# A change to a kernel

A Trainium2 kernel in raw Bass. Each change is traced through the code before it is run; then its result is given, and at the end why.

## The inputs

From the reference program:

~~~python
kernel_name = 'mk_decoder_postln_d1_seqx_r8_e1b203'
~~~

The reference program's inputs, by name, type and shape:

~~~text
x: float32 [1, 1024, 128]
ctx_1024: float32 [1, 6404, 128]
mask_SxS2_ik0: int32 [1024, 6404]
L0_attn_Wq: float32 [128, 128]
L0_attn_bq: float32 [128]
L0_attn_Wk: float32 [128, 8]
L0_attn_bk: float32 [8]
L0_attn_Wv: float32 [128, 8]
L0_attn_bv: float32 [8]
L0_attn_Wo: float32 [128, 128]
L0_attn_bo: float32 [128]
L0_xattn_Wq: float32 [128, 128]
L0_xattn_bq: float32 [128]
L0_xattn_Wk: float32 [128, 128]
L0_xattn_bk: float32 [128]
L0_xattn_Wv: float32 [128, 128]
L0_xattn_bv: float32 [128]
L0_xattn_Wo: float32 [128, 128]
L0_xattn_bo: float32 [128]
L0_ffn_router_w: float32 [8, 128]
L0_ffn_router_b: float32 [8]
L0_ffn_expert_w: float32 [8, 128, 128]
L0_ffn_expert_b: float32 [8, 128]
~~~

## The kernel

This version passes the check below. Parts that the changes do not touch are left out, as marked.

~~~python
from contextlib import ExitStack
import concourse.bass as bass
from concourse import mybir
F32 = mybir.dt.float32
F32R = mybir.dt.float32r
BF16 = mybir.dt.bfloat16
I32 = mybir.dt.int32
U32 = mybir.dt.uint32
U8 = mybir.dt.uint8
ALU = mybir.AluOpType
ACT = mybir.ActivationFunctionType
AX = mybir.AxisListType
ds = bass.ds
P = 128
D = 128
Q = 1024
QT = Q // P
# ... lines 18 to 20 left out
KEYS = 6404
KS, KC = 1024, 256
SBLK, CBLK = KS // P, KC // P
NBLK = SBLK + CBLK
NP = -(-(KEYS - KS) // KC)
KPAD = KS + NP * KC
FRONT = KPAD - KEYS
NB = KPAD // P
KUSE = KS + KC
CHUNKS = KPAD // KC
HALFT = KPAD // 2
PROD = 4 * DH
# ... lines 33 to 37 left out
UNITS = 16
SELF_U = 8
RU = 10
SRU = 8
# ... lines 42 to 47 left out
LOWEST = -3.0e38
# ... lines 49 to 84 left out
RT_AT, ST_AT = ring(rt_order, 2), ring(st_order, 3)
FREED = {"rt": ("rt_free", 0), "mrow": ("mrow_free", 1), "mk": ("mk_done", 1),
         "st": ("st_free", 0), "mcol": ("mexp", 1), "mv": ("mv_done", 1)}
# ... lines 88 to 98 left out
def decoder_layer(nc, t, out):
    ctx = ExitStack()
    with ctx:
# ... lines 102 to 109 left out
        x = sb("x", [P, QT, D])
# ... lines 111 to 141 left out
        Vs = sb("Vs", [P, QT, VW])
# ... lines 143 to 145 left out
        mxs = sb("mxs", [P, 2, 2, QT])
        mxc = sb("mxc", [P, 2, 2 + NP, QT])
        finx = sb("finx", [P, QT])
# ... lines 149 to 157 left out
        down = sb("down", [P, NP])
        steer = sb("steer", [1, 2], I32)
        sc1 = sb("sc1", [P, 8])
        stat = sb("stat", [P, QT, 6])
        mv = sb("mv", [P, QT, 2])
        rstd, shift = sb("rstd", [P, QT]), sb("shift", [P, 4])
        lg = sb("lg", [P, 6, QT, E])
        rsm = sb("rsm", [P, 4, QT])
# ... lines 166 to 170 left out
        maskI = [big[:, k * HALFT:(k + 1) * HALFT] for k in range(2)]
        dead8 = big[:, m0:m0 + HALFT // 4].bitcast(U8)
        acc8 = big[:, m0 + HALFT // 4:m0 + 3 * HALFT // 4].bitcast(U8)
        acc = big[:, m0 + 3 * HALFT // 4:m0 + 3 * HALFT // 4 + KPAD // 2].bitcast(BF16)
        kx_hi = big[:, 0:KUSE].bitcast(F32R)
        kx_lo = big[:, KUSE:2 * KUSE].bitcast(F32)
        s0_ = 2 * KUSE
        cdead, cpart, penr = (big[:, s0_ + k * KC:s0_ + (k + 1) * KC].bitcast(F32) for k in range(3))
        fx = big[:, s0_ + 3 * KC:s0_ + 3 * KC + 2 * P].bitcast(F32)
        s1_ = s0_ + 3 * KC + 2 * P
        we = big[:, s1_:s1_ + E * D].bitcast(F32).rearrange("p (e o) -> p e o", e=E)
        s2_ = s1_ + E * D
        G_W = 2 * KUSE
        gint = big[:, s2_:s2_ + G_W].rearrange("p (t k) -> p t k", k=KUSE)
        grow = big[:, s2_ + G_W:s2_ + 2 * G_W].bitcast(BF16).rearrange("p (t k) -> p t k", k=KUSE)
        gcol = big[:, s2_ + 2 * G_W:s2_ + 3 * G_W].bitcast(BF16).rearrange("p (t k) -> p t k", k=KUSE)
        def experts_room(first):
            room = big[:, first:first + 7 * HALF].bitcast(F32)
            return (room[:, 0:4 * HALF].rearrange("p (t e) -> p t e", e=4 * D),
                    room[:, 4 * HALF:6 * HALF].rearrange("p (t e) -> p t e", e=2 * D),
                    room[:, 6 * HALF:7 * HALF].rearrange("p (t e) -> p t e", e=D))
        e_prod, e_two, e_sum = zip(experts_room(0), experts_room(s2_))
        vroom = Vx[:, :, :, :].rearrange("p b h w -> p (b h w)")
        qfull, qlow, qhigh = vroom[:, 0:Q], vroom[:, Q:2 * Q], vroom[:, 2 * Q:3 * Q].bitcast(F32R)
        q0z = [vroom[:, (6 + h) * HALF:(7 + h) * HALF] for h in range(DIRECT)]
        q0hi = [vroom[:, (8 + h) * HALF:(9 + h) * HALF].bitcast(F32R) for h in range(DIRECT)]
        kz, khi = vroom[:, 5 * Q:6 * Q], vroom[:, 6 * Q:7 * Q].bitcast(F32R)
        coefT = prob[0:E, 1, :]
        be_rows = [prob[:, 3 + h, 0:HALF].rearrange("p (t d) -> p t d", d=D) for h in range(2)]
        outs = prob[:, 2, :].rearrange("p (t d) -> p t d", d=D)
        qd = {a: dram(f"qd_{a}", [2, DH, HEADS, Q]) for a in "sx"}
        kd, pd = dram("kd", [HEADS, PROD, KPAD]), dram("pd", [1, KUSE])
        od = {a: dram(f"od_{a}", [UNITS, 4, 32, 256]) for a in "sx"}
        RT = [ps(f"RT{n}", [P, Q]) for n in range(2)]
        ST = [ps(f"ST{n}", [P, 512]) for n in range(3)]
        O = ps("O", [P, 512])
        sems = {n_: sem(n_) for n_ in (
            "in_xT in_w0 in_r in_w in_bo pool_step cst q_clean pen_rows bias_ready bias_moved parts_known "
            "w0_ready warm sel_made k_hi s_k_ready s_k_hi s_k_z s_k_stack s_v_ready vs_made "
            "q0_ready q0_hi q0_z q0_stack q_ready q_full q_high q_low q_out q_in0 q_in "
            "mask_in0 mask_in1 mask_used mask_added mask_counts flags steered pen_made pen_out pen_in "
            "ctx_in kd_out kd_more k_clean vx_ones kr0 kr1 kr2 kc0 kc1 vs0 vs1 mx_init x_bias bias_tile dve_chain "
            "rt_ready rt_free st_ready st_free pv mx mx_part mx_split mx_turned mx_copied max_in0 max_in1 "
            "o_copied o_in0 o_in1 o_back o_last den_in rden var std std1 xn xq_high xq_low xq_out xq_in "
            "mkv mctx mk_hi mk_ready mk_done mv_ready mv_done mrow_ready mrow_free mcol mexp mpv rows_done cols_done "
            "grow_in grow_ready gcol_in gcol_ready passed "
            "we_in shifted router_exp coef coefT bias_copied bias_in f_sum f_var f_std out0_done out_done stored").split()}
        def S(name):
            return sems[name]
        block = ctx.enter_context(nc.Block())
        def half_rows(repeated, f):
            first = (DH - PRODUCTS[f]) % DH
            return repeated.rearrange("p r d -> p (r d)")[:, first:first + 64]
        def q_part(a, f, b, j0, j1):
            r, ph = PRODUCTS[f] + 2 * b * DH, j0 // 8
            return (Qs[r:r + 2 * DH, j0:j1, :].bitcast(F32),
                    qd[a].rearrange("p d (u f) q -> (p d) u f q", f=2)
                    [:, j0 - 8 * ph:j1 - 8 * ph, f, ph * HALF:(ph + 1) * HALF])
        def tokens(ph):
            return slice(ph * HALF, (ph + 1) * HALF)
        def tiles(ph):
            return slice(4 * ph, 4 * ph + 4)
        def at(eng, value):
            return value if isinstance(value, int) else eng.snap(value)
        def wait_count(eng, semaphore, value):
            eng.wait_ge(semaphore, value)
            eng.sem_inc(S("passed"), 1)
        def chainer(eng, name):
            n_ = [0]
            def chain(ins):
                n_[0] += 1
                ins.then_inc(S(name), 1)
                eng.wait_ge(S(name), n_[0])
            return chain
        def chunk_at(eng, i):
            return eng.snap(nc.s_assert_within(eng.snap((NP - 1 - i) * KC), 0, KPAD - KS - KC))
        @block.sync
        def _(sp):
            def load(dst, src, name):
                sp.dma_start(dst, src).then_inc(S(name), 16)
            def row(name):
                return t[name].rearrange("(o f) -> o f", o=1)
            def column(name):
                return t[name].rearrange("(p o) -> p o", o=1)
            for h in range(2):
# ... lines 256 to 267 left out
            def max_rows(G):
                sp.wait_ge(S("mx_copied"), G + 1)
# ... lines 270 to 274 left out
            def o_back(a, ph, units):
# ... lines 276 to 278 left out
                if k > 1:
                    before = ("s0", "s1", "x0")[k - 2]
                    sp.wait_ge(S("rt_free"), number(RT_AT, before + " spread"))
# ... lines 282 to 297 left out
            def gather_x_queries(ph, parts=range(4)):
                if 0 not in parts:
                    for k in parts:
                        load(*q_part("x", k // 2, k % 2, 8 * ph, 8 * ph + 8), "xq_in")
                    return
                sp.wait_ge(S("pv"), 64 * (ph + 1))
# ... lines 304 to 307 left out
                for k in parts:
                    load(*q_part("x", k // 2, k % 2, 8 * ph, 8 * ph + 8), "xq_in")
            def more_keys():
                sp.wait_ge(S("steered"), 1)
                n1 = sp.snap(sp.value_load(steer[0:1, 0:1], min_val=1, max_val=NP))
# ... lines 313 to 328 left out
            for h in range(UNITS):
# ... lines 330 to 344 left out
                if h == 2:
                    load(down[:, :], row("countdown").to_broadcast([P, NP]), "in_w")
# ... lines 347 to 357 left out
                if h in (6, 7, 8):
                    if h == 6:
                        sp.wait_ge(S("rt_free"), number(RT_AT, "k"))
# ... lines 361 to 409 left out
            sp.wait_ge(S("stored"), 16 * QT)
        @block.gpsimd
        def _(pool):
# ... lines 413 to 426 left out
            g_.memset(mhalf[:, :], -0.5).then_inc(S("cst"), 1)
            g_.memset(wcol[:, 0:31], 0.0).then_inc(S("cst"), 1)
            g_.memset(wcol[:, 31:32], 1.0).then_inc(S("cst"), 1)
            g_.memset(wcol[:, 32:63], 0.0).then_inc(S("cst"), 1)
            g_.memset(Qs[:, DIRECT:8, :].bitcast(F32), 0.0).then_inc(S("q_clean"), 1)
            steps = [3]
            def step(ins):
                steps[0] += 1
                ins.then_inc(S("pool_step"), 1)
                pool.wait_ge(S("pool_step"), steps[0])
            def load_mask(m):
                q, w = m // 2, m % 2
                if m >= 2:
                    h = (m - 2) * 3 // 4
                    pool.wait_ge(S("mask_used"), m - 1)
                    if h:
                        pool.wait_ge(S(f"max_in{h % 2}"), 16 * (h // 2 + 1))
                    else:
                        pool.wait_ge(S("q_in"), 16 * 4)
                pool.dma_start(maskI[m % 2], t["mask"][q * P:(q + 1) * P, w * HALFT:(w + 1) * HALFT]) \
                    .then_inc(S(f"mask_in{m % 2}"), 16)
            def stack(o, hi, z, sign, name):
                step(g_.tensor_scalar(hi, hi.bitcast(F32), sign, None, ALU.mult))
                g_.tensor_tensor(o, hi.bitcast(F32), z, ALU.add).then_inc(S(name), 1)
            def normalise(a, ph):
                k, w = NORMS[a, ph], tiles(ph)
                pool.wait_ge(S("var"), 4 * k)
                step(g_.tensor_scalar(rstd[:, w], mv[:, w, 1], EPS, None, ALU.add))
                g_.tensor_tensor(rstd[:, w], rstd[:, w], mhalf[:, :], ALU.pow).then_inc(S("std"), 1)
                pool.wait_ge(S("std"), k)
                for q in range(4 * ph, 4 * ph + 4):
                    g_.tensor_scalar(x[:, q, :], x[:, q, :], mv[:, q, 0:1], rstd[:, q:q + 1],
                                     ALU.subtract, ALU.mult).then_inc(S("xn"), 1)
            def split_max(G):
                pool.wait_ge(S("mx"), G + 1)
                if G:
                    pool.wait_ge(S("mx_turned"), G)
                parts = finx[:, :].rearrange("p (f t) -> p f t", f=2)
                g_.tensor_copy(mxh[:, :, 0, :], parts).then_inc(S("mx_part"), 1)
# ... lines 466 to 471 stand in the diff
                    pool.wait_ge(S("xq_out"), 32 * ph)
                g_.tensor_tensor(xq_low[:, :], xq_full[:, :], xq_high[:, :].bitcast(F32), ALU.subtract) \
                    .then_inc(S("xq_low"), 1)
            def add_bias(rows, w):
                o = x[:, w, :]
                g_.tensor_tensor(o, o, rows.unsqueeze(1).to_broadcast([P, w.stop - w.start, D]), ALU.add) \
                    .then_inc(S("x_bias"), 1)
            def next_bias(ph):
                pool.wait_ge(S("st_ready"), number(ST_AT, f"s{ph} turn"))
                add_bias(bo_sum[:, :], tiles(ph))
            pool.wait_ge(S("s_k_ready"), 1)
            for m in range(2):
                load_mask(m)
            pool.wait_ge(S("s_k_z"), 2)
            pool.wait_ge(S("s_k_hi"), 2)
            pool.wait_ge(S("s_k_stack"), 1)
            stack(Kself[:, HALF:Q], khi[:, HALF:Q], kz[:, HALF:Q], rowk[:, 6:7], "s_k_stack")
            pool.wait_ge(S("q0_hi"), 2)
            pool.wait_ge(S("q0_z"), 2)
            pool.wait_ge(S("q0_stack"), 1)
            stack(Qs[:, 1, :], q0hi[1], q0z[1], rowk[:, 7:8], "q0_stack")
            for h in range(2):
                pool.wait_ge(S("q_full"), h + 1)
                pool.wait_ge(S("q_high"), h + 1)
                g_.tensor_tensor(qlow[:, tokens(h)], qfull[:, tokens(h)], qhigh[:, tokens(h)].bitcast(F32), ALU.subtract) \
                    .then_inc(S("q_low"), 1)
            for m in range(2 * QT):
                q, w = m // 2, m % 2
                if m in MAX_AHEAD:
                    split_max(MAX_AHEAD[m])
                sums = acc8[:, w * HALFT:(w + 1) * HALFT]
                pool.wait_ge(S(f"mask_in{m % 2}"), 16 * (m // 2 + 1))
                if m >= 3:
                    pool.wait_ge(S("mask_added"), m)
                g_.tensor_scalar(sums if q == 0 else dead8, maskI[m % 2].bitcast(U32), 1.0, 0.0, ALU.min, ALU.max) \
                    .then_inc(S("mask_used"), 1)
                if m in MAX_BETWEEN:
                    split_max(MAX_BETWEEN[m])
                if q:
                    pool.wait_ge(S("mask_used"), m + 1)
                    g_.tensor_tensor(sums.bitcast(I32), sums.bitcast(I32), dead8.bitcast(I32), ALU.add) \
                        .then_inc(S("mask_added"), 1)
                else:
                    pool.sem_inc(S("mask_added"), 1)
                if m in MAX_BEHIND:
                    split_max(MAX_BEHIND[m])
                if m + 2 < 2 * QT:
                    load_mask(m + 2)
                if m in (3, 4):
                    pool.wait_ge(S("parts_known"), 1)
                    g_.tensor_copy((Kr, Kc)[m - 3][:, :], rowk[:, 2:3].to_broadcast([P, KUSE])).then_inc(S("k_clean"), 1)
                if m == 5:
                    for f in range(2):
                        g_.tensor_copy(sel[:, :, f, :, :], ident[0:64, 0:64].rearrange("p (u f j) -> p j f u", f=2, j=4)
                                       [:, :, f, :].unsqueeze(3).to_broadcast([64, 4, 8, DH])).then_inc(S("sel_made"), 1)
                if m == 6:
                    pool.wait_ge(S("in_bo"), 48)
                    add_bias(bo["s"][:, :], slice(0, QT))
                if m == 7:
                    pool.wait_ge(S("in_w"), 16 * 15)
                    g_.tensor_copy(bv_wide[:, :], bv_x[:, :].to_broadcast([P, P])).then_inc(S("bias_tile"), 1)
                if m == 13:
                    pool.wait_ge(S("q_out"), 64)
                    pool.wait_ge(S("kd_out"), 64)
# ... lines 536 to 542 stand in the diff
            split_max(12)
            low_x_queries(0)
            pool.wait_ge(S("st_free"), number(ST_AT, "bias"))
            step(g_.tensor_tensor(bo_sum[:, :], bo_sum[:, :], bo["x"][:, :], ALU.add))
            next_bias(0)
            split_max(13)
            pool.wait_ge(S("steered"), 1)
            g_.tensor_scalar(penr, cdead, sc1[:, 0:1], None, ALU.mult).then_inc(S("pen_made"), 1)
            n1 = pool.snap(pool.value_load(steer[0:1, 0:1], min_val=1, max_val=NP))
            n = pool.snap(n1 + 1)
            slow = pool.snap(pool.value_load(steer[0:1, 1:2], min_val=0, max_val=1))
            def norm_work(j):
                if j == 1:
                    normalise("s", 1)
                if j == 2:
                    low_x_queries(1)
                    next_bias(1)
                if j == 9:
                    normalise("x", 0)
            def head_rows(U, f):
                return kd[2 * (U % 8) + f]
            def usual():
                def load_rows(U, part):
                    w = (slice(0, 512), slice(512, KS), slice(KS, KUSE))[part]
                    if U and part < 2:
                        pool.wait_ge(S("rt_ready"), number(RT_AT, ("row", SELF + RU * (U - 1) + (3, 7)[part])))
                    elif U:
                        pool.wait_ge(S("mrow_ready"), number(RT_AT, ("row", SELF + RU * (U - 1) + 9)))
                    for f in range(2):
                        r = PRODUCTS[f]
                        pool.dma_start(Kr[r:r + PROD, w].bitcast(F32), head_rows(U, f)[:, w]).then_inc(S(f"kr{part}"), 16)
                def load_cols(j, half):
                    w = slice(half * KUSE // 2, (half + 1) * KUSE // 2)
                    if j and half == 0:
                        pool.wait_ge(S("st_ready"), number(ST_AT, (X(j - 1, 4), 1)))
                    elif j:
                        pool.wait_ge(S("mcol"), number(ST_AT, (X(j - 1, 9), 1)))
                    for f in range(2):
                        r = PRODUCTS[f]
                        pool.dma_start(Kc[r:r + PROD, w].bitcast(F32), head_rows(j, f)[:, w]).then_inc(S(f"kc{half}"), 16)
                def stage_v(j, half):
                    w, h = slice(5 * half, 5 * half + 5), 2 * (j % 8)
                    if j and half == 0:
                        pool.wait_ge(S("pv"), PV[X(j - 1, 4)])
                    elif j:
                        pool.wait_ge(S("mpv"), CBLK * (j + 1))
                    g_.tensor_copy(vst[:, w, :, :], Vx[:, w, h:h + 2, :]).then_inc(S(f"vs{half}"), 1)
                pool.dma_start(ctxm[:, :], t["ctxT"][:, (NP - 1) * KC:NP * KC]).then_inc(S("mctx"), 16)
                load_rows(0, 0)
                load_rows(0, 1)
                split_max(14)
                load_cols(0, 0)
                stage_v(0, 0)
                split_max(15)
                pool.wait_ge(S("kd_more"), 65)
                load_rows(0, 2)
                load_cols(0, 1)
                pool.wait_ge(S("mv_done"), 2)
# ... lines 601 to 606 stand in the diff
                    if j:
                        load_cols(j, 1)
                        stage_v(j, 1)
                    if j + 2 < UNITS:
# ... lines 611 to 618 stand in the diff
                        load_rows(j + 3, 0)
            def any_keys():
                def places(i):
                    return slice(0, KS) if i is None else ds(pool.snap(i * KC + KS), KC)
                def fetch(dst, view, ph, i, count):
                    w, keys = (slice(0, KS), slice(KPAD - KS, KPAD)) if i is None else \
                        (slice(KS, KUSE), ds(chunk_at(pool, i), KC))
                    for h in range(2):
                        pool.dma_start(gint[:, :, w], t["mask"].rearrange("(t p) k -> p t k", p=P)
                                       [:, 4 * ph + 2 * h:4 * ph + 2 * h + 2, keys]).then_inc(S(view + "_in"), 16)
                        wait_count(pool, S(view + "_in"), at(pool, count * 32 + (16 * h + 16)))
                        g_.tensor_scalar(dst[:, 2 * h:2 * h + 2, w], gint[:, :, w], 0.0, None, ALU.is_equal) \
                            .then_inc(S(view + "_ready"), 1)
                        wait_count(pool, S(view + "_ready"), at(pool, count * 2 + (h + 1)))
                def rows_of(U, i, count):
                    if not isinstance(count, int):
                        wait_count(pool, S("rows_done"), count)
                    w = slice(0, KS) if i is None else slice(KS, KUSE)
                    for f in range(2):
                        r = PRODUCTS[f]
                        pool.dma_start(Kr[r:r + PROD, w].bitcast(F32), head_rows(U, f)[:, places(i)]) \
                            .then_inc(S("kr0"), 16)
                    fetch(grow, "grow", U // 8, i, count)
                def cols_of(j, i, count):
                    if not isinstance(count, int):
                        wait_count(pool, S("cols_done"), count)
                    w = slice(0, KS) if i is None else slice(KS, KUSE)
                    for f in range(2):
                        r = PRODUCTS[f]
                        pool.dma_start(Kc[r:r + PROD, w].bitcast(F32), head_rows(j, f)[:, places(i)]) \
                            .then_inc(S("kc0"), 16)
                    h = 2 * (j % 8)
                    if i is None:
                        g_.tensor_copy(vst[:, 0:SBLK, :, :], Vx[:, 0:SBLK, h:h + 2, :]).then_inc(S("vs0"), 1)
                    else:
                        g_.tensor_copy(vst[:, SBLK:NBLK, :, :], Vx[:, ds(pool.snap(i * CBLK + SBLK), CBLK), h:h + 2, :]) \
                            .then_inc(S("vs0"), 1)
                    fetch(gcol, "gcol", j // 8, i, count)
                split_max(14)
                with pool.Fori(0, n1) as i:
                    wait_count(pool, S("mkv"), pool.snap(i + 1))
                    pool.dma_start(ctxm[:, :], t["ctxT"][:, ds(chunk_at(pool, i), KC)]).then_inc(S("mctx"), 16)
                wait_count(pool, S("kd_more"), pool.snap(n1 * 64 + 1))
                wait_count(pool, S("mv_done"), n)
                rows_of(0, None, 0)
                split_max(15)
                cols_of(0, None, 0)
                for U in range(UNITS + 1):
                    j = U - 1
                    if U < UNITS:
                        with pool.Fori(0, n1) as i:
                            rows_of(U, i, pool.snap(n * U + i + 1))
                        if U + 1 < UNITS:
                            rows_of(U + 1, None, pool.snap(n * (U + 1)))
# ... lines 673 to 678 stand in the diff
                            cols_of(j, i, pool.snap(n * j + i + 1))
                        if j + 1 < UNITS:
                            cols_of(j + 1, None, pool.snap(n * (j + 1)))
            pool.wait_ge(S("st_free"), number(ST_AT, "v1"))
            before = steps[0]
            with pool.If(slow == 0):
                usual()
            with pool.Else():
                steps[0] = before
                any_keys()
            def add(o, a, b):
                step(g_.tensor_tensor(o, a, b, ALU.add))
            def upper_experts(ph, q0, q1):
                pool.wait_ge(S("st_free"), number(ST_AT, f"u{4 * ph + q1 - 1}"))
                w = slice(q0, q1)
                add(e_two[ph][:, w, :], e_prod[ph][:, w, 0:2 * D], e_prod[ph][:, w, 2 * D:4 * D])
                add(e_sum[ph][:, w, :], e_two[ph][:, w, 0:D], e_two[ph][:, w, D:2 * D])
            pool.wait_ge(S("o_copied"), 2 * UNITS)
            for q in range(2, 4):
                pool.dma_start(aTr[P - DH - 64 * (1 - q // 2):P - 64 * (1 - q // 2), (q % 2) * 256:(q % 2 + 1) * 256],
                               osb[32 * q:32 * q + DH, 1, :]).then_inc(S("o_last"), 16)
            upper_experts(0, 0, 2)
            pool.wait_ge(S("st_free"), number(ST_AT, "b0"))
            pool.wait_ge(S("f_sum"), 4 * 4)
            add(x[:, 0:4, :], x[:, 0:4, :], be_rows[0])
            upper_experts(0, 2, 4)
            pool.wait_ge(S("xn"), 16)
            g_.tensor_tensor(x[:, 0:4, :], x[:, 0:4, :], e_sum[0][:, :, :], ALU.add).then_inc(S("bias_in"), 1)
            pool.wait_ge(S("f_var"), 4)
            step(g_.tensor_scalar(rstd[:, 0:4], mv[:, 0:4, 1], EPS, None, ALU.add))
            step(g_.tensor_tensor(rstd[:, 0:4], rstd[:, 0:4], mhalf[:, :], ALU.pow))
            for q in range(4):
                g_.tensor_scalar(outs[:, q, :], x[:, q, :], mv[:, q, 0:1], rstd[:, q:q + 1], ALU.subtract, ALU.mult) \
                    .then_inc(S("out0_done"), 1)
            upper_experts(1, 0, 1)
            upper_experts(1, 1, 2)
            pool.sem_inc(S("bias_in"), 1)
            upper_experts(1, 2, 3)
            pool.sem_inc(S("bias_in"), 1)
        @block.vector
        def _(dve):
            v = nc.vector
            marked = [0]
            def mark(ins):
                marked[0] += 1
                ins.then_inc(S("dve_chain"), 1)
            def settle():
                dve.wait_ge(S("dve_chain"), marked[0])
            def ch(ins):
                mark(ins)
                settle()
# ... lines 730 to 742 left out
            for f in range(2):
                r = PRODUCTS[f]
                parts = ident[:, r:r + PROD].rearrange("p (a w d) -> p a w d", a=2, w=2)
                mark(v.tensor_reduce(rowc[:, f, 0:1], ident[:, r:r + 2 * DH], AX.X, ALU.add))
                mark(v.tensor_reduce(rowc[:, f, 1:2], ident[:, r + 2 * DH:r + PROD], AX.X, ALU.add))
                mark(v.tensor_tensor(rowc[:, f, 2:3], ident[:, 66 * f:66 * f + 1], ident[:, 66 * f + 33:66 * f + 34],
                                     ALU.add))
                mark(v.tensor_reduce(rowc[:, f, 3:4], parts[:, :, 0, :], AX.XY, ALU.add))
                mark(v.tensor_reduce(rowc[:, f, 4:5], parts[:, :, 1, :], AX.XY, ALU.add))
                mark(v.tensor_copy(rowc[:, f, 5:6], ident[:, PENROWS[f]:PENROWS[f] + 1]))
            settle()
            ch(v.tensor_tensor(rowk[:, 0:6], rowc[:, 0, :], rowc[:, 1, :], ALU.add))
            dve.sem_inc(S("parts_known"), 1)
            mark(v.tensor_tensor(rowk[:, 6:7], rowk[:, 0:1], rowk[:, 1:2], ALU.subtract))
            mark(v.tensor_tensor(rowk[:, 7:8], rowk[:, 3:4], rowk[:, 4:5], ALU.subtract))
            mark(v.tensor_scalar(rowk[:, 8:9], rowk[:, 4:5], SCALE, None, ALU.mult))
            settle()
            dve.wait_ge(S("bias_ready"), 1)
            ch(v.tensor_copy(krep[:, :], O[:, 0:1]))
            mark(v.tensor_scalar(kcon[:, :], krep[:, :], rowk[:, 1:2], rowk[:, 2:3], ALU.mult, ALU.add))
            ch(v.tensor_scalar(qrep[:, :], O[:, 1:1 + DIRECT], SCALE, None, ALU.mult))
            mark(v.tensor_scalar(qcon[:, :], qrep[:, :], rowk[:, 4:5], rowk[:, 5:6], ALU.mult, ALU.add))
            settle()
            dve.sem_inc(S("bias_moved"), 1)
            dve.wait_ge(S("s_k_ready"), 1)
            v.tensor_scalar(kz[:, 0:HALF], ST[1][:, :], rowk[:, 1:2], kcon[:, 0:1], ALU.mult, ALU.add) \
                .then_inc(S("s_k_z"), 1)
            dve.wait_ge(S("q0_hi"), 1)
            dve.wait_ge(S("q0_z"), 1)
            v.scalar_tensor_tensor(out=Qs[:, 0, :], in0=q0hi[0].bitcast(F32), scalar=rowk[:, 7:8], in1=q0z[0],
                                   op0=ALU.mult, op1=ALU.add).then_inc(S("q0_stack"), 1)
            dve.wait_ge(S("s_k_z"), 1)
            dve.wait_ge(S("s_k_hi"), 1)
            v.scalar_tensor_tensor(out=Kself[:, 0:HALF], in0=khi[:, 0:HALF].bitcast(F32), scalar=rowk[:, 6:7],
                                   in1=kz[:, 0:HALF], op0=ALU.mult, op1=ALU.add).then_inc(S("s_k_stack"), 1)
            dve.wait_ge(S("in_r"), 48)
            v.tensor_scalar(bq["s"][:, :], bq["s"][:, :], SCALE, None, ALU.mult).then_inc(S("bias_moved"), 1)
            def ready(key):
                dve.wait_ge(S("rt_ready"), number(RT_AT, key))
# ... lines 782 to 791 stand in the diff
                bank = ready(("row", r))
                freed(v.tensor_reduce(mxs[:, h % 2, c2, :].rearrange("p (f t) -> p f t", f=2)[:, :, q],
                                      bank[:, :].rearrange("p (f k) -> p f k", f=2), AX.X, ALU.max))
                if r == SELF_U:
                    dve.wait_ge(S("s_v_ready"), 1)
                    settle()
                    v.tensor_tensor(Vs[:, :, 0:DH], ST[2][:, 0:QT * DH].rearrange("p (b d) -> p b d", d=DH),
                                    bv_s[:, :].unsqueeze(1).to_broadcast([P, QT, DH]), ALU.add) \
# ... lines 800 to 813 stand in the diff
                    dve.wait_ge(S("mx_init"), 1)
                if u < SRU:
                    freed(max_of(ready(("row", r)), mxc[:, U % 2, u // 4, :], u))
                    return
                if u > SRU:
                    return
                done = dve.snap(n1 * (2 * U))
                with dve.Fori(0, n1) as i:
                    for k in range(2):
                        wait_count(dve, S("mrow_ready"), dve.snap(done + i * 2 + (k + 1)))
                        max_of(RT[RT_AT["row", r + k][2]], mxc[:, U % 2, ds(dve.snap(i + 2), 1), :]
# ... lines 825 to 831 stand in the diff
                dve.wait_ge(S("k_hi"), 1)
                freed(v.scalar_tensor_tensor(out=kz, in0=src, scalar=bk_x[:, 0:1], in1=khi.bitcast(F32),
                                             op0=ALU.add, op1=ALU.subtract))
            def more_keys():
                w = slice(KS, KUSE)
                src = RT[RT_AT["km"][2]][:, 0:KC]
                with dve.Fori(0, n1) as i:
                    wait_count(dve, S("mk_ready"), dve.snap(i + 1))
                    wait_count(dve, S("kd_more"), dve.snap(i * 64 + 1))
                    v.tensor_scalar(kx_hi[:, w], src, bk_x[:, 0:1], None, ALU.add).then_inc(S("mk_hi"), 1)
                    wait_count(dve, S("mk_hi"), dve.snap(i + 1))
                    v.scalar_tensor_tensor(out=kx_lo[:, w], in0=src, scalar=bk_x[:, 0:1], in1=kx_hi[:, w].bitcast(F32),
                                           op0=ALU.add, op1=ALU.subtract).then_inc(S("mk_done"), 1)
            def count_flags():
                M = ready("count")
                mark(v.tensor_scalar(cdead, M[:, 0:KC], 0.0, None, ALU.is_equal))
                mark(v.tensor_reduce(fl[:, 0:1], M[:, 0:KC], AX.X, ALU.max))
                dve.wait_ge(S("dve_chain"), marked[0] - 1)
                freed(v.scalar_tensor_tensor(out=cpart, in0=M[:, 0:KC], scalar=float(Q), in1=cdead,
                                             op0=ALU.is_equal, op1=ALU.add))
                dve.wait_ge(S("rt_free"), number(RT_AT, "count"))
                ch(v.tensor_reduce(fl[:, 1:2], cpart, AX.X, ALU.min))
                ch(v.tensor_scalar(fl[:, 1:2], fl[:, 1:2], -1.0, 1.0, ALU.mult, ALU.add))
                for k in range(2):
                    v.tensor_scalar(fx[:, k * P:(k + 1) * P], ident[:, :], fl[:, k:k + 1], None, ALU.mult) \
                        .then_inc(S("flags"), 1)
            def steering():
                M = ready("flags")
                live = M[:, 0:P].rearrange("p (g k) -> p k g", g=4)[:, 0:7, :]
                mark(v.tensor_reduce(sc1[:, 0:1], M[:, 0:P], AX.X, ALU.max))
                mark(v.scalar_tensor_tensor(out=sm[:, :].rearrange("p (k g) -> p k g", g=4), in0=live, scalar=0.0,
                                            in1=downx[:, :].rearrange("p (k g) -> p k g", g=4), op0=ALU.is_gt, op1=ALU.mult))
                freed(v.tensor_reduce(sc1[:, 1:2], M[:, P:2 * P], AX.X, ALU.max))
                settle()
                mark(v.tensor_reduce(sc1[:, 2:3], sm[:, :], AX.X, ALU.max))
                ch(v.tensor_scalar(sc1[:, 3:4], sc1[:, 0:1], 0.0, None, ALU.is_equal))
                dve.wait_ge(S("rt_free"), number(RT_AT, "flags"))
                ch(v.scalar_tensor_tensor(out=sc1[:, 4:5], in0=sc1[:, 1:2], scalar=0.0, in1=sc1[:, 3:4],
                                          op0=ALU.is_gt, op1=ALU.max))
                ch(v.scalar_tensor_tensor(out=sc1[:, 5:6], in0=sc1[:, 4:5], scalar=float(NP), in1=sc1[:, 2:3],
# ... lines 872 to 877 left out
                dve.sem_inc(S("steered"), 1)
# ... lines 879 to 892 left out
            def residual(a, ph):
# ... lines 894 to 897 left out
                dve.wait_ge(S("rt_free"), number(RT_AT, f"{a}{ph} y"))
# ... lines 899 to 905 left out
            def router_max(ph):
# ... lines 907 to 909 left out
                dve.wait_ge(S("rt_free"), number(RT_AT, f"x{ph} logits"))
                ch(v.tensor_reduce(rsm[:, 0, w], lg[:, 0, w], AX.X, ALU.max))
                v.tensor_tensor(lg[:, 1, w], lg[:, 0, w], bc(rsm[:, 0, w]), ALU.subtract).then_inc(S("shifted"), 1)
                ch(v.tensor_tensor(lg[:, 3, w], lg[:, 0, w], bc(rsm[:, 0, w]), ALU.is_equal))
                ch(v.tensor_tensor(lg[:, 3, w], lg[:, 3, w], down[:, NP - E:NP].unsqueeze(1).to_broadcast([P, 4, E]),
                                   ALU.mult))
                ch(v.tensor_reduce(rsm[:, 1, w], lg[:, 3, w], AX.X, ALU.max))
                ch(v.tensor_tensor(lg[:, 4, w], lg[:, 3, w], bc(rsm[:, 1, w]), ALU.is_equal))
            def router_weights(ph):
                w = tiles(ph)
                dve.wait_ge(S("router_exp"), ph + 1)
                ch(v.tensor_reduce(rsm[:, 2, w], lg[:, 2, w], AX.X, ALU.add))
# ... lines 922 to 924 left out
            def lower_experts(k):
# ... lines 926 to 936 left out
                dve.sem_inc(S("rt_free"), 1)
            def last_upper_experts():
# ... lines 939 to 946 left out
                dve.sem_inc(S("rt_free"), 1)
            n1 = None
            for s in range(-LEAD, STEPS):
                r = s + LEAD
                if s == KV:
                    dve.wait_ge(S("steered"), 1)
                    n1 = dve.snap(dve.value_load(steer[0:1, 0:1], min_val=1, max_val=NP))
                    dve.sem_inc(S("mrow_free"), 1)
                    dve.sem_inc(S("kd_more"), 1)
# ... lines 956 to 960 left out
                if s == 70:
# ... lines 962 to 964 left out
                    mark(v.tensor_copy(downx[:, 0:NP], down[:, :]))
# ... lines 966 to 1014 left out
            dve.wait_ge(S("rt_free"), number(RT_AT, "b1"))
# ... lines 1016 to 1033 left out
        def _(act):
            def first_query(h):
                act.wait_ge(S("q0_ready"), h + 1)
                src = (ST[0], O)[h]
                nc.scalar.activation(q0hi[h], src[:, :], ACT.Identity, bias=qrep[:, h:h + 1], scale=SCALE) \
                    .then_inc(S("q0_hi"), 1)
                nc.scalar.activation(q0z[h], src[:, :], ACT.Identity, bias=qcon[:, h:h + 1], scale=rowk[:, 8:9]) \
                    .then_inc(S("q0_z"), 1)
            def ready(key):
                act.wait_ge(S("st_ready"), number(ST_AT, key))
                return ST[ST_AT[key][2]]
            def freed(ins):
                ins.then_inc(S("st_free"), 1)
            def max_copy(G, bank=None):
                act.wait_ge(S("mx_turned"), G + 1)
# ... lines 1049 to 1051 left out
                nc.scalar.copy(mxr[:, G % 2, :], turned).then_inc(S("mx_copied"), 1)
            def copy_o(G):
                act.wait_ge(S("pv"), SELF_U * (G + 1))
# ... lines 1055 to 1085 left out
            def more_columns(j):
                before = act.snap(n1 * j)
                with act.Fori(0, n1) as i:
                    done = act.snap(before + i)
                    for k in range(2 * CBLK):
                        b, f = SBLK + k // 2, k % 2
                        s = X(j, b)
                        if f == 0:
                            act.wait_ge(S("pv"), PV[s - SLOTS])
# ... lines 1095 to 1098 left out
            def exponential(s, f):
                bank = ready((s, f))
                if f == 0:
                    if s - SLOTS in PV:
                        act.wait_ge(S("pv"), PV[s - SLOTS])
# ... lines 1104 to 1134 left out
            for s in range(STEPS):
                G = s // SELF_U if s < SELF else UNITS + (s - SELF) // NBLK
                first = s % SELF_U == 0 if s < SELF else (s - SELF) % NBLK == 0
                if s == 43:
                    act.wait_ge(S("rt_ready"), number(RT_AT, "k"))
# ... lines 1140 to 1149 left out
                if s == KV:
                    act.wait_ge(S("steered"), 1)
                    n1 = act.snap(act.value_load(steer[0:1, 0:1], min_val=1, max_val=NP))
# ... lines 1153 to 1173 left out
            def upper_part(q):
                bank = ready(f"u{q}")
                act.wait_ge(S("coef"), q // 4 + 1)
                for e in range(4):
                    ins = nc.scalar.activation(e_prod[q // 4][:, q % 4, e * D:(e + 1) * D], bank[:, e * D:(e + 1) * D],
                                               ACT.Identity, scale=lg[:, 5, q, 4 + e:5 + e])
                freed(ins)
# ... lines 1181 to 1215 left out
        def _(pe):
            mmul = nc.tensor.matmul
            pe.sem_inc(S("mexp"), 1)
            pe.sem_inc(S("mpv"), CBLK)
            pe.sem_inc(S("mkv"), 1)
            pe.sem_inc(S("mk_done"), 1)
            pe.sem_inc(S("mv_done"), 1)
# ... lines 1223 to 1238 left out
            def rt_done(ins):
                ins.then_inc(S("rt_ready"), 1)
            def st_done(ins):
                ins.then_inc(S("st_ready"), 1)
# ... lines 1243 to 1253 left out
            def project_values_s(b0, b1):
# ... lines 1255 to 1259 left out
                if b1 == QT:
                    mm.then_inc(S("s_v_ready"), 1)
            def turn_max(G, bank=None):
                pe.wait_ge(S("mx_split"), G + 1)
# ... lines 1264 to 1268 left out
                mm.then_inc(S("mx_turned"), 1)
# ... lines 1270 to 1310 left out
            def self_values(c):
# ... lines 1312 to 1314 left out
                pe.wait_ge(S("st_free"), number(ST_AT, (c, 1)))
                add_values([Vs[:, b, :]] * 2, c % SLOTS, g if b == 0 else None).then_inc(S("pv"), 1)
# ... lines 1317 to 1358 left out
            def project_out(a, ph, w):
                o = rt_place(f"{a}{ph} y")
                pe.wait_ge(S("rt_free"), number(RT_AT, f"{a}{ph} spread"))
# ... lines 1362 to 1370 left out
            def have_turned(a, ph):
                pe.wait_ge(S("st_free"), number(ST_AT, f"{a}{ph} turn"))
# ... lines 1373 to 1402 left out
            def expert_biases(ph):
                o = rt_place("b1") if ph else st_place("b0")
                pe.wait_ge(S("st_free"), number(ST_AT, f"c{ph}"))
# ... lines 1406 to 1445 left out
            for s in range(KV):
# ... lines 1447 to 1470 left out
                if s in TURN:
                    pe.wait_ge(S("mx_copied"), TURN[s] + 1)
# ... lines 1473 to 1475 left out
            n1 = pe.snap(pe.value_load(steer[0:1, 0:1], min_val=1, max_val=NP))
            n = pe.snap(n1 + 1)
            slow = pe.snap(pe.value_load(steer[0:1, 1:2], min_val=0, max_val=1))
            def row_products(o, U, u, f, gen):
                if u < SRU:
                    parts = [(u % 4, slice(512 * (u // 4), 512 * (u // 4) + 512), 0)]
                else:
                    parts = [(2 * (u - SRU) + k, slice(KS, KUSE), KC * k) for k in range(2)]
                for q, w, c in parts:
# ... lines 1485 to 1498 left out
            def cross(gen):
# ... lines 1500 to 1506 left out
                def row(r, f):
# ... lines 1508 to 1518 left out
                    if not f:
                        mm.then_inc(S("rt_ready" if u < SRU else "mrow_ready"), 1)
# ... lines 1521 to 1523 left out
                def more_rows(U, before):
                    with pe.Fori(0, n1) as i:
                        have_rows(pe.snap(n * U + i + 2))
                        done = pe.snap(n1 * U + i)
                        pe.wait_ge(S("rt_free"), before)
# ... lines 1529 to 1535 left out
                def col(s, f):
# ... lines 1537 to 1545 left out
                    mm.then_inc(S("st_ready" if b < SBLK else "mcol"), 1)
                def values(s):
# ... lines 1548 to 1555 left out
                    mm.then_inc(S("pv" if b < SBLK else "mpv"), 1)
                def more_cols(j, before):
                    with pe.Fori(0, n1) as i:
                        have_cols(pe.snap(n * j + i + 2))
                        done = pe.snap((n1 * j + i) * (2 * CBLK))
                        pe.wait_ge(S("st_free"), before)
# ... lines 1562 to 1573 left out
                def chunks():
# ... lines 1575 to 1579 left out
                    with pe.Fori(0, n1) as i:
# ... lines 1581 to 1583 left out
                        pe.wait_ge(S("rt_free"), number(RT_AT, ("row", KV + LEAD - 1)))
                        pe.wait_ge(S("st_free"), number(ST_AT, (KV - 1, 1)))
# ... lines 1586 to 1590 left out
                for s in range(KV, STEPS):
# ... lines 1592 to 1626 left out
                    if s in TURN:
                        pe.wait_ge(S("mx_copied"), TURN[s] + 1)
# ... lines 1629 to 1662 left out
def kernel(**inputs):
# ... lines 1664 to 1669 left out
    laid = {
# ... lines 1671 to 1678 left out
        "countdown": np.arange(NP, 0, -1).astype(np.float32),
# ... lines 1680 to 1690 left out
~~~

## The check

Each version is built for the chip and then run in the instruction-level simulator with its race detector on. The run must end, and the outputs must be finite and agree with the reference within bounds. A version can fail by a data race, a semaphore race, a deadlock, NaN or inf, wrong values, a read of memory that it has not written, or a refusal by the build. The simulator fills memory that was never written with NaN and refuses most reads of bytes that still belong to an earlier tile. The race detector takes semaphore waits and drains, with what follows from them, as order. Queue order serves between TensorE's matmuls and transposes, except in the row-tile case below; on another engine it does not order a compute instruction's write after an earlier compute instruction's read, whatever the distance. It also counts as data races, when nothing orders them, two engines on one PSUM bank and 32-partition quadrant, reads included; two matmuls from different row tiles of one tiling mode into one bank and quadrant; and two Pool instructions in which different Q7 cores both read or both write the same 16 partitions, the cores being counted from each operand's start partition. A wait on an engine's compute instruction covers its earlier compute instructions. Most reads of SBUF or PSUM bytes last written under another tensor's name are refused, padding included.

## Change 1, to the kernel above

~~~diff
--- before.py
+++ after.py
@@ -466,6 +466,19 @@
                 pool.wait_ge(S("mx_part"), G + 1)
                 g_.tensor_tensor(mxh[:, :, 1, :], parts, mxh[:, :, 0, :].bitcast(F32), ALU.subtract) \
                     .then_inc(S("mx_split"), 1)
+            def merge_max(U, parts):
+                pool.wait_ge(S("mx"), UNITS + U + 1)
+                pool.wait_ge(S("mx_split"), UNITS + U)
+                M = mxc[:, U % 2, :, :]
+                for k in range(0, parts - 1, 2):
+                    for c in range(QT):
+                        before = M[:, 0, c:c + 1] if k == 0 else finx[:, c:c + 1]
+                        if k + 2 < parts:
+                            ins = g_.tensor_scalar(finx[:, c:c + 1], before, M[:, k + 1, c:c + 1], M[:, k + 2, c:c + 1],
+                                                   ALU.min, ALU.min)
+                        else:
+                            ins = g_.tensor_scalar(finx[:, c:c + 1], before, M[:, k + 1, c:c + 1], None, ALU.min)
+                    step(ins)
             def low_x_queries(ph):
                 pool.wait_ge(S("st_free"), number(ST_AT, f"s{ph} q"))
                 if ph:
@@ -536,7 +549,7 @@
                     g_.tensor_copy(Vx[:, :, :, DH:VW], real[:, :].unsqueeze(2).unsqueeze(3).to_broadcast([P, NB, HEADS, 1])) \
                         .then_inc(S("vx_ones"), 1)
                 if m == 9:
-                    g_.memset(mxc[:, :, :, :], LOWEST).then_inc(S("mx_init"), 1)
+                    g_.memset(mxc[:, :, :, :], -LOWEST).then_inc(S("mx_init"), 1)
             normalise("s", 0)
             pool.wait_ge(S("mask_added"), 2 * QT)
             g_.tensor_copy(acc, acc8).then_inc(S("mask_counts"), 1)
@@ -601,6 +614,7 @@
                 stage_v(0, 1)
                 for part in range(3):
                     load_rows(1, part)
+                merge_max(0, 3)
                 split_max(UNITS)
                 load_rows(2, 0)
                 for j in range(UNITS):
@@ -611,8 +625,9 @@
                         load_rows(j + 2, 1)
                         load_rows(j + 2, 2)
                     if j + 1 < UNITS:
+                        merge_max(j + 1, 3)
+                        split_max(UNITS + j + 1)
                         load_cols(j + 1, 0)
-                        split_max(UNITS + j + 1)
                         stage_v(j + 1, 0)
                     norm_work(j)
                     if j + 3 < UNITS:
@@ -673,6 +688,7 @@
                     if j >= 0:
                         norm_work(j)
                     if U < UNITS:
+                        merge_max(U, 2 + NP)
                         split_max(UNITS + U)
                     if j >= 0:
                         with pool.Fori(0, n1) as i:
@@ -782,10 +798,6 @@
                 return RT[RT_AT[key][2]]
             def freed(ins):
                 ins.then_inc(S("rt_free"), 1)
-            def whole_max(G, parts):
-                if G:
-                    dve.wait_ge(S("mx_split"), G)
-                v.tensor_reduce(finx[:, :], parts.rearrange("p c f -> p f c"), AX.X, ALU.max, negate=True).then_inc(S("mx"), 1)
             def self_max(r):
                 h, u = r // SELF_U, r % SELF_U
                 c2, q = u // 4, u % 4
@@ -800,14 +812,17 @@
                         .then_inc(S("vs_made"), 1)
                 if u == SELF_U - 1:
                     dve.wait_ge(S("rt_free"), number(RT_AT, ("row", r)))
-                    whole_max(h, mxs[:, h % 2, :, :])
+                    if h:
+                        dve.wait_ge(S("mx_split"), h)
+                    v.tensor_reduce(finx[:, :], mxs[:, h % 2, :, :].rearrange("p c f -> p f c"), AX.X, ALU.max, negate=True) \
+                        .then_inc(S("mx"), 1)
             def max_of(bank, o, u):
                 o = o.rearrange("p (f t) -> p f t", f=2)
                 src = bank[:, :].rearrange("p (f k) -> p f k", f=2)
                 if u < SRU:
-                    return v.tensor_reduce(o[:, :, u % 4], src, AX.X, ALU.max)
+                    return v.tensor_reduce(o[:, :, u % 4], src, AX.X, ALU.max, negate=True)
                 return v.tensor_reduce(o[:, :, 2 * (u - SRU):2 * (u - SRU) + 2],
-                                       src.rearrange("p f (t k) -> p f t k", t=2), AX.X, ALU.max)
+                                       src.rearrange("p f (t k) -> p f t k", t=2), AX.X, ALU.max, negate=True)
             def cross_max(r):
                 U, u = (r - SELF) // RU, (r - SELF) % RU
                 if r == SELF:
@@ -825,7 +840,7 @@
                                .rearrange("p o f -> p (o f)"), SRU + k).then_inc(S("mrow_free"), 1)
                 dve.wait_ge(S("rt_free"), number(RT_AT, ("row", r - 1)))
                 wait_count(dve, S("mrow_free"), dve.snap(n1 * (2 * U + 2) + 1))
-                whole_max(UNITS + U, mxc[:, U % 2, :, :])
+                dve.sem_inc(S("mx"), 1)
             def last_keys():
                 dve.wait_ge(S("in_w"), 16 * 15)
                 src = ready("k")[:, 0:KS]
~~~

### Trace

1. The diff, hunk by hunk.
   - Hunk 1 adds `merge_max(U, parts)` on Pool. It waits on `mx` and `mx_split`, reads `mxc[:, U % 2]`, writes `finx`, and calls `step` once per `k`.
   - Hunk 2 makes the `mxc` memset `-LOWEST`, i.e. +3.0e38.
   - Hunk 3, in `usual`, puts `merge_max(0, 3)` before `split_max(UNITS)`.
   - Hunk 4, in the `usual` loop, adds `merge_max(j + 1, 3)` and moves `split_max(UNITS + j + 1)` ahead of `load_cols(j + 1, 0)`.
   - Hunk 5, in `any_keys`, adds `merge_max(U, 2 + NP)`.
   - Hunk 6 removes `whole_max` from Vector.
   - Hunk 7 writes the self maximum inline and makes `max_of` use `negate=True`.
   - Hunk 8 replaces the cross `whole_max` with `dve.sem_inc(S("mx"), 1)`.

2. Arithmetic of the merge. NP = ceil((6404 - 1024) / 256) = ceil(21.02) = 22, so `mxc` has 24 parts.
   - With parts = 3, `range(0, 2, 2)` gives k = 0 only, combining parts 0, 1 and 2.
   - With parts = 24, k runs 0, 2, ..., 22. k = 0 takes parts 0, 1, 2; k = 10 takes 11 and 12; k = 20 takes 21 and 22; k = 22 fails `k + 2 < parts` and takes 23 alone.
   - That is 12 values of k, each part used once. Each part holds the negated maximum, and the minimum of negated maxima is the negated overall maximum. Unused parts hold +3.0e38, neutral under min. The values are right.

3. Operand legality. `g_.tensor_scalar(finx[:, c:c + 1], before, M[:, k + 1, c:c + 1], M[:, k + 2, c:c + 1], ALU.min, ALU.min)` takes `[P, 1]` SBUF operands, and both pointer scalars come from one tensor, hence one dtype. Pool already takes pointer scalars in `normalise`. No PSUM is touched. Each Q7 core stays on its own partitions.

4. Does Pool read `mxc` before Vector has finished writing it? The increment is now a bare `dve.sem_inc(S("mx"), 1)`, a sequencer action that by itself does not wait for the datapath. It stands behind `dve.wait_ge(S("rt_free"), number(RT_AT, ("row", r - 1)))` and `wait_count(dve, S("mrow_free"), dve.snap(n1 * (2 * U + 2) + 1))`. These cover the eight `freed` reductions and all 2 * n1 reductions of this U. The memset is covered too, since Vector waits `mx_init` at the first cross row. Those waits close the question.

5. Who protects `mxc[:, U % 2]` from Vector's writes for U + 2, now that the reader is Pool and the cross wait on `mx_split` is gone?
   - In `usual`, `merge_max(0, 3)` ends with `step`, which waits on Pool. Only afterwards does Pool issue `load_rows(2, 0)`. At j = 0, `merge_max(1, 3)` precedes `load_rows(3, 0)`; at j = 12, `merge_max(13, 3)` precedes `load_rows(15, 0)`.
   - TensorE's first row product for U + 2 reads that `Kr` part, and Vector waits `rt_ready` before writing. The `kr0` wait on TensorE is in omitted lines, but it is the wait that makes the `Kr` data available.
   - In `any_keys`, `rows_of(U + 2, None, ...)` is issued in iteration U + 1, after `merge_max(U, ...)`. The same chain holds.

6. `finx` between its users. Vector's last write is self unit 15, mx = 16. `merge_max(0)` waits mx >= 17 and mx_split >= 16, so that write and split 15's reads are done. For U = 7 it waits mx_split >= 23, which is split 22 complete. Between successive k, `step(ins)` follows the last of eight column instructions, and a wait on it covers the earlier seven. The following `split_max` reads after the final step. No data race appears.

7. Can the reordered `load_cols(j + 1, 0)` close a cycle? Before it, `load_rows(j + 2, 2)` already waits `mrow_ready` for row `SELF + RU * (j + 1) + 9`, so TensorE has produced all rows of unit j + 1. Vector then only has its reductions to finish. The `mx_turned` value needed belongs to unit j, whose columns precede those of j + 1. Neither needs columns j + 1. At j = 15 there is neither merge nor load. No cycle here.

8. The added `step` calls and their neighbour, the If/Else. `step` holds a Python count: `steps[0] += 1`, then `pool.wait_ge(S("pool_step"), steps[0])`. Do both branches raise it equally?
   - The printed code is `before = steps[0]`, `with pool.If(slow == 0): usual()`, `with pool.Else(): steps[0] = before`, `any_keys()`.
   - Take B = `before`. Both branches call `norm_work` for j = 0..15, giving one step at j = 1 (`normalise("s", 1)`) and one at j = 9 (`normalise("x", 0)`). Before the change each branch added 2 and left B + 2, so whichever ran agreed.
   - Now `usual` has `merge_max(0, 3)` plus `merge_max(j + 1, 3)` for j = 0..14. That is 16 merges of 1 step, leaving `pool_step` at B + 18.
   - `any_keys` has 16 merges of 12 steps, 192, leaving B + 194. Its body is traced last, so the Python count after the If is B + 194 whatever runs.

9. What follows the If? `def add(o, a, b): step(g_.tensor_tensor(o, a, b, ALU.add))`, first met in `upper_experts(0, 0, 2)`. That first add builds a wait for `pool_step` >= B + 195.
   - On the `usual` branch the add raises the semaphore to B + 19. Every other increment of `pool_step` stands on Pool behind this wait. The 176 missing increments never come.
   - No line after the Else reconciles the counts; those lines are printed.
   - Pool stops, `bias_in` and `out0_done` never arrive, and `stored` cannot reach 16 * QT.

10. Which branch runs? The final computation of `steer` and the inputs are left out, so the flag cannot be worked out exactly. The branch for `slow == 0` is named `usual` and is laid out for one extra chunk: `kd_more` 65 = 64 * 1 + 1 and `mv_done` 2. It carries the tuned prefetching, which suggests it is the path the drawn inputs take. On the other branch the count B + 194 agrees and nothing above fails.

11. Weighing. Values, `mxc` reuse, `finx` reuse and the moved load all close. One fault remains: 1 step per merge in one branch and 12 in the other, with a single count used afterwards. On the `usual` path it hangs on every schedule at the first `add` after the If. A pass would need the inputs to steer into `any_keys`. The forecast is a hang.

Verdict before the run: it deadlocks (chance of passing: 9 in 100).

### Result

The version deadlocked.

~~~text
DeadlockException: Deadlock detected!
simulate(): machine quiescent with 27 timeline(s) still parked — deadlock:
  core 0 I-10193: parked on SemWait { wait: SyncWait { sync_type: semaphore, id: 206, ant_name: Some("shifted"), wait_mode: sem_ge_imm, wait_value: Some(2), wait_reg: None }, receive_overhead_ns: 8 }
  core 0 I-14322: parked on SemWait { wait: SyncWait { sync_type: semaphore, id: 208, ant_name: Some("coef"), wait_mode: sem_ge_imm, wait_value: Some(2), wait_reg: None }, receive_overhead_ns: 29 }
  core 0 I-356: parked on SemWait { wait: SyncWait { sync_type: semaphore, id: 215, ant_name: Some("out0_done"), wait_mode: sem_ge_imm, wait_value: Some(1), wait_reg: None }, receive_overhead_ns: 0 }
  core 0 I-6065: parked on SemWait { wait: SyncWait { sync_type: semaphore, id: 105, ant_name: Some("pool_step"), wait_mode: sem_ge_imm, wait_value: Some(202), wait_reg: None }, receive_overhead_ns: 35 }
  core 0 I-7640: parked on SemWait { wait: SyncWait { sync_type: semaphore, id: 211, ant_name: Some("bias_in"), wait_mode: sem_ge_imm, wait_value: Some(1), wait_reg: None }, receive_overhead_ns: 7 }
[cut]
~~~

## Trying a fix

Steps 8 and 9 found this. Pool is parked on `pool_step` at 202, which is B + 195 with B = 7, while `usual` reaches only 26. A repair must make each merge count equally in both branches; `merge_max` is the one shared place.

~~~diff
--- before.py
+++ after.py
@@ -480,4 +480,8 @@
                             ins = g_.tensor_scalar(finx[:, c:c + 1], before, M[:, k + 1, c:c + 1], None, ALU.min)
                     step(ins)
+                missing = (2 + NP) // 2 - parts // 2
+                if missing:
+                    steps[0] += missing
+                    pool.sem_inc(S("pool_step"), missing)
             def low_x_queries(ph):
                 pool.wait_ge(S("st_free"), number(ST_AT, f"s{ph} q"))
~~~

A merge of 3 parts takes one step and adds 11; a merge of 24 takes 12 and adds none. Both branches end at B + 194, so the first `add` waits for a count it can reach. The added increment follows the completed wait of its merge's last step, so it lets no wait pass early. The wait at 202 lies behind the loop, so the merges have already run; a fault in the expert tail could still show. Chance of passing: 90 in 100.

The patched version passed the check.

The run confirms that equal counts end the hang; the patched version was not run on a chip. The patch leaves the steering alone, so the check executed `usual`, and the 12-step merges of `any_keys` rest on the code alone. The patch cures the fault: each wait still follows its own instruction, and no overlap or part of the change is given up. "A repair must make each merge count equally in both branches" is too strict, since it is enough that the totals of the arms agree: by the count, one increment of 176 behind `usual()`, inside the same arm, would serve too; that was not run. "`usual` reaches only 26" is off by one: `usual` ends at 25, and the first `add` makes 26.

## Why change 1 failed

The rule comes from the code: a wait built from a Python count needs that many increments on the branch taken. `steps[0] = before` aligns only the start of the Else, and later code inherits the total of the arm traced last. Before the change the arms agreed because both held the same `normalise` steps. A chip would wait forever as well, since the increments do not exist in the program that runs.

The trace in hindsight. The forecast was right, and steps 8 and 9 decided it. Step 7 is false at one trip: "Before it, `load_rows(j + 2, 2)` already waits `mrow_ready`". At j = 14 the guard `j + 2 < UNITS` is 16 < 16, so no such load or wait precedes `merge_max(15, 3)`. The patched version keeps that order and ran to the end. Step 10 could not work out the flag from the printed lines and inferred the branch from the name `usual`, its one-chunk counts and its prefetching; the parked wait settles it, since on the other branch the count would have been met. Step 5 leaned on an omitted `kr0` wait, and the patched version bears it out in the simulator for `usual`; its part on `any_keys` was not executed.

To carry over. When a change adds counted waits inside an arm of a runtime If, total the increments of each arm and compare them with the Python count that code after the If inherits. An arm that makes fewer increments than that count can leave a wait after the If unreachable, and one that makes more can let it pass early.
